# A change to a kernel

A Trainium2 kernel in raw Bass for eight cores. Each change is traced through the code before it is run; then its result is given, and at the end why.

## The inputs

From the reference program:

~~~python
kernel_name = 'mk_seq_preln_d1_jaxref_2048_1f938b'
def setup_inputs(seed: int = 0):
    np.random.seed(seed)
    _w = jnp.asarray
    def _L0_attn_setup():
        import jax, jax.numpy as jnp
        import numpy as np
        B, S, HIDDEN, H = (4, 4096, 2048, 16)
        HD = HIDDEN // H
        def apply_rope(x, inv_freq):
            seq_len = x.shape[1]
            t = jnp.arange(seq_len, dtype=jnp.float32)[:, None]
            angle = t * inv_freq[None, :]
            sin = jnp.sin(angle)[None, :, None, :]
            cos = jnp.cos(angle)[None, :, None, :]
            x1, x2 = (x[..., ::2], x[..., 1::2])
            return jnp.concatenate([x1 * cos - x2 * sin, x1 * sin + x2 * cos], axis=-1)
        key = jax.random.key(seed)
        ks = jax.random.split(key, 5)
        x = jax.random.normal(ks[0], (B, S, HIDDEN), dtype=jnp.float32)
        scale = 1.0 / np.sqrt(HIDDEN)
        wq = jax.random.normal(ks[1], (HIDDEN, HIDDEN), dtype=jnp.float32) * scale
        wk = jax.random.normal(ks[2], (HIDDEN, HIDDEN), dtype=jnp.float32) * scale
        wv = jax.random.normal(ks[3], (HIDDEN, HIDDEN), dtype=jnp.float32) * scale
        wo = jax.random.normal(ks[4], (HIDDEN, HIDDEN), dtype=jnp.float32) * scale
        inv_freq = (1.0 / 10000.0 ** (np.arange(0, HD, 2, dtype=np.float32) / HD)).astype(np.float32)
        inv_freq = jnp.asarray(inv_freq)
        return {'x': x, 'wq': wq, 'wk': wk, 'wv': wv, 'wo': wo, 'inv_freq': inv_freq}
    _L0_attn_in = _L0_attn_setup()
    def _L0_ffn_setup():
        import jax, jax.numpy as jnp
        import numpy as np
        ZERO_POINT = 128.0
        def _dequant(wq, scale):
            return (wq.astype(jnp.float32) - ZERO_POINT) * scale[:, None]
        key = jax.random.key(seed)
        ks = jax.random.split(key, 7)
        H, I = (2048, 8192)
        B, S = (2, 2048)
        hidden_state = jax.random.normal(ks[0], (B, S, H), dtype=jnp.float32)
        gate_w = jax.random.randint(ks[1], (I, H), 0, 256, dtype=jnp.int32)
        up_w = jax.random.randint(ks[2], (I, H), 0, 256, dtype=jnp.int32)
        down_w = jax.random.randint(ks[3], (H, I), 0, 256, dtype=jnp.int32)
        gate_scale = jax.random.uniform(ks[4], (I,), dtype=jnp.float32) * 0.02
        up_scale = jax.random.uniform(ks[5], (I,), dtype=jnp.float32) * 0.02
        down_scale = jax.random.uniform(ks[6], (H,), dtype=jnp.float32) * 0.02
        return {'hidden_state': hidden_state, 'gate_w': gate_w, 'gate_scale': gate_scale, 'up_w': up_w, 'up_scale': up_scale, 'down_w': down_w, 'down_scale': down_scale}
    _L0_ffn_in = _L0_ffn_setup()
    _d = {
        "L0_attn_x": _L0_attn_in["x"],
        "L0_attn_wq": _L0_attn_in["wq"],
        "L0_attn_wk": _L0_attn_in["wk"],
        "L0_attn_wv": _L0_attn_in["wv"],
        "L0_attn_wo": _L0_attn_in["wo"],
        "L0_attn_inv_freq": _L0_attn_in["inv_freq"],
        "L0_ffn_gate_w": _L0_ffn_in["gate_w"],
        "L0_ffn_gate_scale": _L0_ffn_in["gate_scale"],
        "L0_ffn_up_w": _L0_ffn_in["up_w"],
        "L0_ffn_up_scale": _L0_ffn_in["up_scale"],
        "L0_ffn_down_w": _L0_ffn_in["down_w"],
        "L0_ffn_down_scale": _L0_ffn_in["down_scale"],
    }
    _x0 = _d["L0_attn_x"]
    _d["L0_attn_x"] = jax.random.normal(jax.random.fold_in(jax.random.key(seed), 1), (1, 16384, 2048), dtype=_x0.dtype)
    del _x0
    return _d
~~~

## The kernel

This version passes the check below. Parts that the changes do not touch are left out, as marked.

~~~python
import contextlib
import numpy as np
import concourse.bass as bass
import concourse.mybir as mybir
import concourse.bass_utils as _bass_utils
from concourse.bass_utils import run_bass_kernel_spmd
_orig_run_command = _bass_utils.run_command
def _run_command_ldw(cmd, *args, **kwargs):
    cmd = ["--enable-ldw-opt=true" if c == "--enable-ldw-opt=false" else c
           for c in cmd]
    return _orig_run_command(cmd, *args, **kwargs)
_bass_utils.run_command = _run_command_ldw
F32 = mybir.dt.float32
BF16 = mybir.dt.bfloat16
U8 = mybir.dt.uint8
AF = mybir.ActivationFunctionType
ALU = mybir.AluOpType
AXX = mybir.AxisListType.X
S_OWN = 2048
D = 2048
H = 16
HD = 128
FI = 8192
NT = S_OWN // 128
NQ = S_OWN // 32
NIT = FI // 128
NPAIR = NIT // 2
NU = 2 * NPAIR + 2
INV_SQRT_HD = float(1.0 / np.sqrt(np.float32(HD)))
LN_EPS = 1e-5
MASK_NEG = -1e30
P0 = 16512
R0 = P0 + 3072
R1 = R0 + 65536
R2 = R1 + 65536
R3 = R2 + 32768
R4 = R3 + 12288
R5 = R4 + 24576
def proj_group(n):
    if n < 24:
        return n % 2, n // 2, 0
    if n < 32:
        return (n - 24) // 4, 12 + (n - 24) % 4, 0
    if n < 64:
        return 2 + (n - 32) // 16, (n - 32) % 16, 0
    m = n - 64
    return 4 + m // 16, (m % 16) // 4, m % 4
def quad_end(w):
    return (28, 32, 48, 64)[w] if w < 4 else 64 + 16 * (w - 3)
def x_tile(x_own, t):
    return x_own[t * 128:(t + 1) * 128, :].rearrange("(r k) f -> k r f", r=16)
def step_groups(t):
    if t == 0:
        return ()
    if t <= 12:
        return (2 * t - 2, 2 * t - 1)
    return (24 + t - 13,)
CHUNKS = (1, 2, 3, 4, 5, 6, 7, 0)
def unit(v):
    if v < 2:
        return 0, v, (0,)
    if v < NU - 2:
        return v // 2, v % 2, (0, 1)
    return 0, v % 2, (1,)
def sum_slot_free(sn):
    return (sn - 8) // 5, (0, 2, 4, 5, 6)[(sn - 8) % 5]
def down_by_dve(j):
    f, q, jj = j // 56, j % 56 // 8, j % 8
    before = (0, 1, 1, 2, 2, 3, 4)[q] * 8
    return 40 * f + before + (jj + 1 if q not in (1, 3) else 0)
def down_by_act(j):
    f, q, jj = j // 56, j % 56 // 8, j % 8
    before = (0, 0, 1, 1, 2, 2, 2)[q] * 8
    return 16 * f + before + (jj + 1 if q in (1, 3) else 0)
def stage_count(u):
    return sum(64 if v < 16 else 16 for v in range(u % 3, u + 1, 3))
def build():
    nc = bass.Bass("TRN2", target_bir_lowering=False)
    inp = lambda name, shape, dt: nc.dram_tensor(name, shape, dt, kind="ExternalInput").ap()
    x_own = inp("x_own", [S_OWN, D], F32)
    wv_t = inp("wv_t", [4, 128, 8192], F32)
    wk_t = inp("wk_t", [4, 128, 8192], F32)
    wq_t = inp("wq_t", [4, 128, 8192], F32)
    woT = inp("woT", [D, D], F32)
    gu_t = inp("gu_t", [NIT, 128, 4096], U8)
    wd_t = inp("wd_t", [32, 128, 4096], U8)
    gscale = inp("gscale", [128, NIT], F32)
    uscale = inp("uscale", [128, NIT], F32)
    dscale = inp("dscale", [128, D], F32)
    invf = inp("invf", [128, 64], F32)
    ident_bf = inp("ident_bf", [128, 128], BF16)
    mask_bf = inp("mask_bf", [128, 512], BF16)
    out_rows = nc.dram_tensor("out_rows", [S_OWN, D], F32, kind="ExternalOutput").ap()
    q_sc = nc.dram_tensor("q_sc", [NT, 128, 2048], BF16)
    k_sc = nc.dram_tensor("k_sc", [NT, 128, 2048], BF16)
    vg_sc = nc.dram_tensor("vg_sc", [NT, 128, 2048], BF16)
    y1_sc = nc.dram_tensor("y1_sc", [S_OWN, D], F32)
    a_sc = [nc.dram_tensor(f"a_sc{i}", [7, 8, 128, 2048], BF16) for i in range(2)]
    with contextlib.ExitStack() as ctx:
        sem = lambda name: ctx.enter_context(nc.semaphore(name))
        sem_n = lambda name, n: [sem(f"{name}{i}") for i in range(n)]
        at = lambda name, shape, dt, off: nc.alloc_sbuf_tensor_at(name, shape, dt, offset=off)
        s_ident = sem("s_ident")
        s_mask = sem("s_mask")
        s_const = sem("s_const")
        s_x = sem_n("s_x", 2)
        s_w = sem_n("s_w", 2)
        s_wo = sem("s_wo")
        s_stg = sem_n("s_stg", 3)
        s_at = sem_n("s_at", 2)
        s_av = sem_n("s_av", 2)
        s_xr = sem_n("s_xr", 2)
        s_y1s = sem_n("s_y1s", 2)
        s_gu = sem_n("s_gu", 2)
        s_hst = sem_n("s_hst", 2)
        s_uq = sem_n("s_uq", 16)
        s_ar = sem_n("s_ar", 4)
        s_dsc = sem("s_dsc")
        s_y1b = sem_n("s_y1b", 4)
        s_os = sem_n("s_os", 4)
        s_eps = sem("s_eps")
        s_bn = sem("s_bn")
        s_ag = sem("s_ag")
        s_ln = sem("s_ln")
        s_nm = sem("s_nm")
        s_app = sem("s_app")
        s_tp = sem("s_tp")
        s_tea = sem("s_tea")
        s_ted = sem("s_ted")
        s_pmm = sem("s_pmm")
        s_pev = sem("s_pev")
        s_qk = sem("s_qk")
        s_max = sem("s_max")
        s_exp = sem("s_exp")
        s_rden = sem("s_rden")
        s_norm = sem("s_norm")
        s_ptr = sem("s_ptr")
        s_pte = sem("s_pte")
        s_pv = sem("s_pv")
        s_oev = sem("s_oev")
        s_ymm = sem("s_ymm")
        s_yadd = sem("s_yadd")
        s_xv = sem("s_xv")
        s_xp = sem("s_xp")
        s_wv = sem("s_wv")
        s_wa = sem("s_wa")
        s_p = sem_n("s_p", 2)
        s_cp = sem_n("s_cp", 2)
        s_c21 = sem_n("s_c21", 2)
        s_y = sem_n("s_y", 2)
        s_c12 = sem_n("s_c12", 2)
        s_z = sem_n("s_z", 2)
        s_c22a = sem_n("s_c22a", 2)
        s_c11a = sem_n("s_c11a", 2)
        s_c22 = sem_n("s_c22", 2)
        s_c11 = sem_n("s_c11", 2)
        s_sg = sem_n("s_sg", 2)
        s_h = sem_n("s_h", 2)
        s_hc = sem_n("s_hc", 2)
        s_bv = sem("s_bv")
        s_ba = sem("s_ba")
        s_dj = sem("s_dj")
        s_dm = sem("s_dm")
        s_eva = sem("s_eva")
        s_evv = sem("s_evv")
        s_dd = sem("s_dd")
        s_om = sem("s_om")
        s_oa = sem("s_oa")
        s_o11 = sem("s_o11")
        s_os11 = sem("s_os11")
        ident = at("ident", [128, 128], BF16, P0)
        mask = at("mask", [128, 512], BF16, P0 + 256)
        gsc = at("gsc", [128, NIT], F32, P0 + 1280)
        usc = at("usc", [128, NIT], F32, P0 + 1536)
        invf_s = at("invf_s", [128, 64], F32, P0 + 1792)
        eps = at("eps", [128, 1], F32, P0 + 2048)
        bn6 = [at(f"bn6_{i}", [128, 24], F32, P0 + 2112 + 96 * i) for i in range(2)]
        mv = [at(f"mv{i}", [128, 2], F32, P0 + 2304 + 32 * i) for i in range(2)]
        lnv = [at(f"lnv{i}", [128, 1], F32, P0 + 2368 + 32 * i) for i in range(2)]
        rstd = [at(f"rstd{i}", [128, 1], F32, P0 + 2432 + 32 * i) for i in range(2)]
        negmr = [at(f"negmr{i}", [128, 1], F32, P0 + 2496 + 32 * i) for i in range(2)]
        nmx = [at(f"nmx{i}", [128, 4], F32, P0 + 2560 + 32 * i) for i in range(2)]
        den = [at(f"den{i}", [128, 4], F32, P0 + 2624 + 32 * i) for i in range(2)]
        rden = [at(f"rden{i}", [128, 4], F32, P0 + 2688 + 32 * i) for i in range(2)]
        wo = at("wo", [128, 16 * D], BF16, R0)
        xnT = at("xnT", [128, 16 * S_OWN], BF16, R1)
        pw = [at(f"pw{i}", [128, 8192], BF16, R2 + 16384 * i) for i in range(2)]
        stg = [at(f"stg{i}", [128, 2048], BF16, R3 + 4096 * i) for i in range(3)]
        xrow = [at(f"xrow{i}", [128, D], F32, R4 + 8192 * i) for i in range(2)]
        xn = [at(f"xn{i}", [128, D], BF16, R4 + 16384 + 4096 * i) for i in range(2)]
        qt = [at(f"qt{i}", [128, 2048], BF16, R4 + 12288 * i) for i in range(2)]
        kt = [at(f"kt{i}", [128, 2048], BF16, R4 + 12288 * i + 4096) for i in range(2)]
        vt = [at(f"vt{i}", [128, 2048], BF16, R4 + 12288 * i + 8192) for i in range(2)]
        aT = [at(f"aT{i}", [128, 2048], BF16, R2 + 4096 * i) for i in range(2)]
        pf = [at(f"pf{i}", [128, 512], F32, R2 + 8192 + 2048 * i) for i in range(2)]
        pb = [at(f"pb{i}", [128, 512], BF16, R2 + 12288 + 1024 * i) for i in range(2)]
        pT = [at(f"pT{i}", [128, 512], BF16, R2 + 14336 + 1024 * i) for i in range(2)]
        xr = [at(f"xr{i}", [128, D], F32, R2 + 16384 + 8192 * i) for i in range(2)]
        xn2 = [at(f"xn2_{i}", [128, D], BF16, R3 + 4096 * i) for i in range(2)]
        x2q = [[[at(f"x2q{b}{i}{k}", [128, 4096], BF16, R1 + 8192 * (4 * b + 2 * i + k))
                 for k in range(2)] for i in range(2)] for b in range(2)]
        x2s1 = [at(f"x2s1_{b}", [128, 4096], BF16, (R5, R0)[b]) for b in range(2)]
        x2s2 = [at(f"x2s2_{b}", [128, 4096], BF16, (R4, R0 + 8192)[b]) for b in range(2)]
        x2s5 = [at(f"x2s5_{b}", [128, 4096], BF16, (R4 + 12288, R0 + 16384)[b])
                for b in range(2)]
        gu8 = [at(f"gu8_{i}", [128, 4096], U8, (R3 + 8192, R2)[i]) for i in range(2)]
        wq_at = ((R4 + 10240, R4 + 20480, R4 + 8192, R4 + 22528),
                 (R2 + 4096, R2 + 6144, R2 + 8192, R2 + 10240))
        wq = [[at(f"wq{i}{k}", [128, 1024], BF16, wq_at[i][k]) for k in range(4)]
              for i in range(2)]
        ws_at = (R2 + 12288, R2 + 16384, R0 + 57344, R0 + 61440)
        ws = [at(f"ws{i}", [128, 1024], BF16, ws_at[i // 2] + 2048 * (i % 2)) for i in range(8)]
        m4, c21g, m3, y = ([at(f"{name}_{b}", [128, 512], F32,
                               R0 + 24576 + 4096 * i + 2048 * b) for b in range(2)]
                           for i, name in enumerate(("m4", "c21g", "m3", "yg")))
        sg = [[at(f"sg{b}{i}", [128, 512], F32, R0 + 40960 + 2048 * (4 * b + i))
               for i in range(4)] for b in range(2)]
        hx = [at(f"hx{b}", [128, 7 * 512], BF16, (R2 + 20480, R3)[b]) for b in range(2)]
        h12 = [at(f"h12_{b}", [128, 512], BF16, R2 + 27648 + 2048 * b) for b in range(2)]
        h21 = [at(f"h21_{b}", [128, 512], BF16, R2 + 28672 + 2048 * b) for b in range(2)]
        uq_at = (R1 + 16384, R0, R1, R0 + 16384)
        uq = [at(f"uq{i}", [128, 16384], U8, uq_at[i]) for i in range(4)]
        har_at = (R4 + 12288, R1 + 57344, R1 + 32768, R1 + 49152)
        har = [at(f"har{i}", [128, 4096], BF16, har_at[i]) for i in range(4)]
        wdb_at = (R4, R4 + 4096, R5, R5 + 4096)
        wdb = [at(f"wdb{i}", [128, 2048], BF16, wdb_at[i]) for i in range(4)]
        fe = at("fe", [128, 8 * 512], F32, R0 + 32768)
        c21 = at("c21", [128, 8 * 512], F32, R0 + 49152)
        c12 = at("c12", [128, 8 * 512], F32, R2)
        ot = [at(f"ot{i}", [128, 512], F32, R2 + 16384 + 2048 * i) for i in range(4)]
        y1b = [at(f"y1b{i}", [128, 512], F32, R2 + 24576 + 2048 * i) for i in range(4)]
        dsc = at("dsc", [128, D], F32, R3)
        ps = ctx.enter_context(nc.psum_tensor("ps", [128, 8 * 512], F32))
# ... lines 234 to 236 left out
        def bc_ap(t, offset, dims):
            return bass.AP(tensor=t, offset=offset,
                           ap=[[t.ap().ap[0][0], 128]] + [list(d) for d in dims])
        def wait_units_stored(e, u):
            for v in (u - 2, u - 1, u):
                e.wait_ge(s_stg[v % 3], stage_count(v))
        def x2_place(t, k):
            return x2q[t // 8][t % 8 // 4][k].ap().rearrange(
                "p (c s) -> p c s", c=8)[:, :, t % 4 * 128:(t % 4 + 1) * 128]
        def out_quarter(o):
            i = o % 32
            return (21, i) if i < 8 else (12, i - 8) if i < 16 else ((22, 11)[i % 2], (i - 16) // 2)
        def out_place(o):
            quarter, tt = out_quarter(o)
            tile = (tt // 4) * 8 + (4 if quarter > 20 else 0) + tt % 4
            col = (quarter % 2 == 0) * 1024 + o // 32 * 512
            return slice(tile * 128, (tile + 1) * 128), slice(col, col + 512)
        def out_chunk(o):
            quarter, tt = out_quarter(o)
            return o // 32 * 56 + {21: 16, 12: 32, 22: 48, 11: 48}[quarter] + tt
        def out_tile(o):
            quarter, tt = out_quarter(o)
            return o // 32 * 24 + {21: 0, 12: 8, 22: 16}[quarter] + tt
        block = ctx.enter_context(nc.Block())
        @block.sync
        def _(e):
            e.dma_start(out=xrow[0][:], in_=x_tile(x_own, 0)).then_inc(s_x[0], 16)
            e.dma_start(out=ident[:], in_=ident_bf).then_inc(s_ident, 16)
            e.dma_start(out=xrow[1][:], in_=x_tile(x_own, 1)).then_inc(s_x[1], 16)
            e.dma_start(out=mask[:], in_=mask_bf).then_inc(s_mask, 16)
            e.dma_start(out=gsc[:], in_=gscale).then_inc(s_const, 16)
            e.dma_start(out=usc[:], in_=uscale).then_inc(s_const, 16)
            e.dma_start(out=invf_s[:], in_=invf).then_inc(s_const, 16)
            def store_v(n):
                w, t, _ = proj_group(n)
                u = n // 4
                e.wait_ge(s_pev, n + 1)
                e.dma_start(
                    out=vg_sc.ap()[t][w * 32:(w + 1) * 32, :].rearrange(
                        "(h k) (r d) -> (k r) h d", h=4, r=16),
                    in_=stg[u % 3][:, (n % 4) * 512:(n % 4 + 1) * 512].rearrange(
                        "p (h d) -> p h d", h=4)).then_inc(s_stg[u % 3], 16)
            for t in range(NT):
                if t + 2 < NT:
                    e.wait_ge(s_app, t + 1)
                    e.dma_start(out=xrow[t % 2][:],
                                in_=x_tile(x_own, t + 2)).then_inc(s_x[t % 2], 16)
                if t >= 1:
                    for n in step_groups(t - 1):
                        store_v(n)
            for n in range(step_groups(NT - 1)[0], 64):
                store_v(n)
            def load_qk(i):
                if i >= 2:
                    e.wait_ge(s_qk, 4 * (i - 1))
                if i % 4 == 0:
                    wait_units_stored(e, 44 + i // 4)
                e.dma_start(out=qt[i % 2][:], in_=q_sc.ap()[i]).then_inc(s_at[i % 2], 16)
                e.dma_start(out=kt[i % 2][:], in_=k_sc.ap()[i]).then_inc(s_at[i % 2], 16)
            def load_v(i):
                if i >= 2:
                    e.wait_ge(s_pv, 4 * (i - 1))
                e.dma_start(out=vt[i % 2][:], in_=vg_sc.ap()[i]).then_inc(s_av[i % 2], 16)
            for u in range(16, 48):
                w, tb, _ = proj_group(4 * u)
                dst, fq = (k_sc, w - 4) if w < 8 else (q_sc, w - 8)
                e.wait_ge(s_pev, 4 * u + 4)
                e.dma_start(
                    out=dst.ap()[tb * 4:tb * 4 + 4, :, fq * 512:(fq + 1) * 512].rearrange(
                        "i d f -> d i f"),
                    in_=stg[u % 3].ap().rearrange("d (i f) -> d i f", i=4)).then_inc(
                    s_stg[u % 3], 16)
                if u == 44:
                    e.wait_ge(s_tp, NT)
                    for i in range(2):
                        load_qk(i)
                        load_v(i)
            e.wait_ge(s_pmm, 192)
            e.dma_start(out=xr[0][:], in_=x_own[0:128, :]).then_inc(s_xr[0], 16)
            e.dma_start(out=xr[1][:], in_=x_own[128:256, :]).then_inc(s_xr[1], 16)
            wait_units_stored(e, 47)
            e.dma_start(out=gu8[0][:], in_=gu_t[0]).then_inc(s_gu[0], 16)
            for i in range(2, NT):
                load_qk(i)
                load_v(i)
                if i >= 3:
                    t = i - 1
                    e.wait_ge(s_app, NT + t - 1)
                    e.wait_ge(s_y1s[t % 2], 16 * (t // 2))
                    e.dma_start(out=xr[t % 2][:],
                                in_=x_own[t * 128:(t + 1) * 128, :]).then_inc(s_xr[t % 2], 16)
            e.wait_ge(s_app, 2 * NT - 2)
            e.wait_ge(s_y1s[1], 16 * 7)
            e.dma_start(out=xr[1][:], in_=x_own[(NT - 1) * 128:NT * 128, :]).then_inc(s_xr[1], 16)
            def load_gu(v):
                pair, mat, _ = unit(v)
                if v >= 2:
                    e.wait_ge(s_wa, 4 * (v - 1))
                e.dma_start(out=gu8[v % 2][:], in_=gu_t[2 * pair + mat]).then_inc(
                    s_gu[v % 2], 16)
            def store_h(b, pair, ku):
                e.wait_ge(s_hc[b], 5 * (ku + 1))
                e.dma_start(
                    out=a_sc[b].ap()[:, pair // 4, :,
                                     pair % 4 * 512:(pair % 4 + 1) * 512].rearrange(
                        "m p s -> p m s"),
                    in_=hx[b].ap().rearrange("p (m s) -> p m s", m=7)).then_inc(s_hst[b], 16)
            def load_bytes(quarter, hh, f):
                e.dma_start(out=uq[quarter][:, hh * 4096:(hh + 1) * 4096],
                            in_=wd_t[(f * 4 + quarter) * 4 + hh]).then_inc(
                    s_uq[quarter * 4 + hh], 16)
            def load_h(j):
                m, c = j % 56 // 8, CHUNKS[j % 8]
                for b in range(2):
                    e.dma_start(out=har[j % 4][:, b * 2048:(b + 1) * 2048],
                                in_=a_sc[b].ap()[m, c]).then_inc(s_ar[j % 4], 16)
            def store_11(f, tt):
                rows, cols = out_place(32 * f + 17 + 2 * tt)
                e.wait_ge(s_o11, 8 * f + tt + 1)
                e.dma_start(out=out_rows[rows, cols],
                            in_=c12[:, tt * 512:(tt + 1) * 512]).then_inc(s_os11, 16)
            def wait_chunk_done(j):
                if j % 8 == 7:
                    e.wait_ge(s_dm, (j // 8 + 1) * 8)
                else:
                    e.wait_ge(s_dj, j // 8 * 7 + j % 8 + 1)
# ... lines 363 to 395 left out
                    load_bytes(1, j, 0)
                    load_bytes(3, j, 0)
                if j == 4:
                    e.wait_ge(s_y1s[0], 16 * 8)
                    e.wait_ge(s_y1s[1], 16 * 8)
                    e.dma_start(out=dsc[:], in_=dscale).then_inc(s_dsc, 16)
                if 40 <= j < 56 and j % 2 == 1:
                    hh = j % 8 // 2
                    e.wait_ge(s_bv, down_by_dve(j))
                    for quarter in ((0, 1) if j < 48 else (2, 3)):
                        load_bytes(quarter, hh, 1)
                for o in range(64):
                    if out_chunk(o) == j + 2:
                        if o >= 4:
                            e.wait_ge(s_oa, o - 3)
                        rows, cols = out_place(o)
                        e.dma_start(out=y1b[o % 4][:], in_=y1_sc.ap()[rows, cols]).then_inc(
                            s_y1b[o % 4], 16)
                    if out_chunk(o) == j - 1 and out_quarter(o)[0] != 11:
                        rows, cols = out_place(o)
                        e.wait_ge(s_oa, o + 1)
                        e.dma_start(out=out_rows[rows, cols],
                                    in_=ot[out_tile(o) % 4][:]).then_inc(
                            s_os[out_tile(o) % 4], 16)
                if 57 <= j < 65:
                    store_11(0, j - 57)
            rows, cols = out_place(62)
            e.wait_ge(s_oa, 63)
            e.dma_start(out=out_rows[rows, cols], in_=ot[47 % 4][:]).then_inc(s_os[47 % 4], 16)
            for tt in range(8):
                store_11(1, tt)
            for i in range(4):
                e.wait_ge(s_os[i], 16 * 12)
            e.wait_ge(s_os11, 16 * 16)
        @block.gpsimd
        def _(e):
            for w in range(12):
                src = (wv_t, wk_t, wq_t)[w // 4][w % 4]
                if w >= 2:
                    e.wait_ge(s_pmm, quad_end(w - 2))
                for i in range(4):
                    e.dma_start(out=pw[w % 2][:, i * 2048:(i + 1) * 2048],
                                in_=src[:, i * 2048:(i + 1) * 2048]).then_inc(s_w[w % 2], 16)
                if 2 <= w < 10:
                    for c in (2 * w - 4, 2 * w - 3):
                        e.dma_start(out=wo[:, c * D:(c + 1) * D],
                                    in_=woT[c * 128:(c + 1) * 128, :]).then_inc(s_wo, 16)
            e.wait_ge(s_tea, NT + 8)
            e.wait_ge(s_ted, NT + 8)
            piece = [slice(i * 512, (i + 1) * 512) for i in range(8)]
            for i in piece:
                e.tensor_tensor(x2s1[0][:, i], x2q[0][0][0][:, i], x2q[0][1][1][:, i],
                                ALU.add).then_inc(s_xp, 1)
            e.wait_ge(s_ymm, NQ)
            e.wait_ge(s_tea, NT + 12)
            e.wait_ge(s_ted, NT + 12)
            for i in piece:
                e.tensor_tensor(x2s5[1][:, i], x2q[1][0][0][:, i], x2q[1][0][1][:, i],
                                ALU.add).then_inc(s_xp, 1)
            e.wait_ge(s_tea, 2 * NT)
            e.wait_ge(s_ted, 2 * NT)
            for i in piece:
                e.tensor_tensor(x2s1[1][:, i], x2q[1][0][0][:, i], x2q[1][1][1][:, i],
                                ALU.add).then_inc(s_xp, 1)
            for f in range(2):
                for tt in range(8):
                    sl = slice(tt * 512, (tt + 1) * 512)
                    e.wait_ge(s_eva, 16 * f + 8 + tt + 1)
                    e.wait_ge(s_evv, 40 * f + tt + 1)
                    e.tensor_tensor(fe[:, sl], fe[:, sl], c12[:, sl], ALU.add).then_inc(s_dd, 1)
                for part in range(2):
                    c = (c21, c12)[part]
                    for tt in range(8):
                        sl = slice(tt * 512, (tt + 1) * 512)
                        e.wait_ge(s_evv, 40 * f + 16 + tt + 1)
                        e.wait_ge(s_om, 32 * f + 8 * part + tt + 1)
                        e.tensor_tensor(c[:, sl], fe[:, sl], c[:, sl],
                                        ALU.subtract).then_inc(s_dd, 1)
                for tt in range(8):
                    sl = slice(tt * 512, (tt + 1) * 512)
                    e.wait_ge(s_evv, 40 * f + 32 + tt + 1)
                    e.wait_ge(s_oa, 32 * f + 17 + 2 * tt + 1)
                    e.tensor_tensor(c12[:, sl], c12[:, sl], fe[:, sl], ALU.add).then_inc(s_o11, 1)
        @block.vector
        def _(e):
            e.memset(eps[:], LN_EPS).then_inc(s_eps, 1)
            def ln_stats(u):
                e.wait_ge(s_bn, u + 1)
                e.bn_aggr(mv[u % 2][:], bn6[u % 2][:]).then_inc(s_ag, 1)
            def ln_negmr(u):
                e.wait_ge(s_ln, 2 * u + 2)
                e.tensor_scalar(negmr[u % 2][:], mv[u % 2][:, 0:1], rstd[u % 2][:], -1.0,
                                ALU.mult, ALU.mult).then_inc(s_nm, 1)
            def ln_tile(t):
                e.wait_ge(s_x[t % 2], 16 * (t // 2 + 1))
                for i in range(4):
                    ins = e.bn_stats(bn6[t % 2][:, 6 * i:6 * i + 6],
                                     xrow[t % 2][:, 512 * i:512 * (i + 1)])
                ins.then_inc(s_bn, 1)
                ln_stats(t)
            ln_tile(0)
            ln_negmr(0)
            for t in range(NT):
                if t + 1 < NT:
                    ln_tile(t + 1)
                e.wait_ge(s_tp, t + 1)
                e.tensor_copy(
                    xnT.ap().rearrange("p (c s) -> p c s",
                                       c=16)[:, 0:8, t * 128:(t + 1) * 128],
                    bank_bf(2 * (t % 2)).rearrange("p (c s) -> p c s", c=8)).then_inc(
                    s_ted, 1)
                if t + 1 < NT:
                    ln_negmr(t + 1)
            def make_sum(sn):
                v, i = sn // 5, sn % 5
                left, right, op = ((2, 0, ALU.subtract), (1, 3, ALU.subtract), (0, 3, ALU.add),
                                   (0, 1, ALU.add), (2, 3, ALU.add))[i]
                e.wait_ge(s_wa, 4 * v + (2, 4, 4, 3, 4)[i])
                if sn >= 8:
                    before, p = sum_slot_free(sn)
                    for b in unit(before)[2]:
                        e.wait_ge(s_p[b], 7 * (before - 2 * b) + p + 1)
                e.tensor_tensor(ws[sn % 8][:], wq[v % 2][left][:], wq[v % 2][right][:],
                                op).then_inc(s_wv, 1)
            def make_down(j):
                f, q, jj = j // 56, j % 56 // 8, j % 8
                if q in (1, 3):
                    return
                i, k = ((2, 0), None, (1, 3), None, (0, 3), (0, 1), (2, 3))[q]
                e.wait_ge(s_uq[i * 4 + jj // 2], 16 * (f + 1))
                e.wait_ge(s_uq[k * 4 + jj // 2], 16 * (f + 1))
                if j >= 4:
                    if (j - 4) % 8 == 7:
                        e.wait_ge(s_dm, ((j - 4) // 8 + 1) * 8)
                    else:
                        e.wait_ge(s_dj, (j - 4) // 8 * 7 + (j - 4) % 8 + 1)
# ... lines 532 to 735 left out
            def output(o):
                f = o // 32
                quarter, tt = out_quarter(o)
                _, cols = out_place(o)
                sl = slice(tt * 512, (tt + 1) * 512)
                dst = c12[:, sl]
                if quarter != 11:
                    r = out_tile(o)
                    dst = ot[r % 4][:]
                    e.wait_ge(s_evv, 40 * f + {21: 0, 12: 8, 22: 24}[quarter] + tt + 1)
                    if r >= 4:
                        e.wait_ge(s_os[r % 4], 16 * (r // 4))
                    else:
                        e.wait_ge(s_hst[0], 16 * 32)
                        e.wait_ge(s_dsc, 16)
                else:
                    e.wait_ge(s_dd, 24 * f + 16 + tt + 1)
                src = (c21 if quarter > 20 else c12)[:, sl]
                e.tensor_tensor(dst, src, dsc[:, cols], ALU.mult).then_inc(s_om, 1)
                e.wait_ge(s_om, o + 1)
                e.wait_ge(s_y1b[o % 4], 16 * (o // 4 + 1))
                e.tensor_tensor(dst, dst, y1b[o % 4][:], ALU.add).then_inc(s_oa, 1)
            for j in range(112):
                f, q, jj = j // 56, j % 56 // 8, j % 8
                if q == 2:
                    output(f * 32 + jj)
                if q == 4:
                    output(f * 32 + 8 + jj)
                if q == 6:
                    output(f * 32 + 16 + 2 * jj)
                    output(f * 32 + 17 + 2 * jj)
                if j + 3 < 112:
                    make_down(j + 3)
                if jj == 7 and q in (1, 3, 4, 5, 6):
                    for tt in range(8):
                        eviction(f, q, tt)
        @block.tensor
        def _(e):
            def proj(n):
                w, t, j = proj_group(n)
                e.wait_ge(s_w[w % 2], 64 * (w // 2 + 1))
                if n >= 4:
                    e.wait_ge(s_pev, n - 3)
                for c in range(16):
                    if n < 64:
                        lhsT = xnT[:, c * S_OWN + t * 128:c * S_OWN + (t + 1) * 128]
                        rhs = pw[w % 2][:, c * 512:(c + 1) * 512]
                    else:
                        lhsT = pw[w % 2][:, j * 2048 + c * 128:j * 2048 + (c + 1) * 128]
                        rhs = xnT[:, c * S_OWN + t * 512:c * S_OWN + (t + 1) * 512]
                    ins = e.matmul(bank(4 + n % 4), lhsT, rhs, start=(c == 0),
                                   stop=(c == 15))
                ins.then_inc(s_pmm, 1)
            e.wait_ge(s_ident, 16)
            for t in range(NT):
                if t >= 2:
                    e.wait_ge(s_tea, t - 1)
                    e.wait_ge(s_ted, t - 1)
                e.wait_ge(s_app, t + 1)
                for c in range(16):
                    ins = e.transpose(
                        bank_bf(2 * (t % 2) + c // 8)[:, (c % 8) * 128:(c % 8 + 1) * 128],
                        xn[t % 2][:, c * 128:(c + 1) * 128], ident[:])
                ins.then_inc(s_tp, 1)
                for n in step_groups(t):
                    e.wait_ge(s_tea, t)
                    e.wait_ge(s_ted, t)
                    proj(n)
            e.wait_ge(s_tea, NT)
            e.wait_ge(s_ted, NT)
            for n in range(step_groups(NT - 1)[0] + 1, 192):
                proj(n)
            def second_ln_transposes(t, first_bank):
                if t >= 1:
                    e.wait_ge(s_tea, NT + t)
                    e.wait_ge(s_ted, NT + t)
                e.wait_ge(s_app, NT + t + 1)
                for c in range(16):
                    ins = e.transpose(
                        bank_bf(first_bank + c // 8)[:, (c % 8) * 128:(c % 8 + 1) * 128],
                        xn2[t % 2][:, c * 128:(c + 1) * 128], ident[:])
                ins.then_inc(s_tp, 1)
            e.wait_ge(s_mask, 16)
            e.wait_ge(s_pev, 192)
            e.wait_ge(s_wo, 16 * 16)
            for n in range(NQ + 7):
                if n < NQ:
                    i, a = n // 4, (n // 4) % 2
                    if n % 4 == 0:
                        e.wait_ge(s_at[a], 32 * (i // 2 + 1))
                    if n >= 2:
                        e.wait_ge(s_exp, n - 1)
                    e.matmul(bank(2 + n % 2), ident[:], mask[:], start=True, stop=False)
                    q3 = qt[a].ap().rearrange("p (c r) -> p r c", r=16)
                    k4 = kt[a].ap().rearrange("p (h r k) -> p r h k", h=H, r=16)
                    for j in range(4):
                        r = (n % 4) * 4 + j
                        ins = e.matmul(bank(2 + n % 2)[:, j * 128:(j + 1) * 128],
                                       q3[:, r, :], k4[:, r, :, :],
                                       start=False, stop=(j == 3))
                    ins.then_inc(s_qk, 1)
                q = n - 2
                if 0 <= q < NQ:
                    e.wait_ge(s_norm, q + 1)
                    if q >= 1:
                        e.wait_ge(s_pte, q)
                    for j in range(4):
                        ins = e.transpose(bank_bf(4)[:, j * 128:(j + 1) * 128],
                                          pb[q % 2][:, j * 128:(j + 1) * 128], ident[:])
# ... lines 845 to 941 left out
                        ins.then_inc(s_dj, 1)
        @block.scalar
        def _(e):
            def ln_rstd(u):
                e.wait_ge(s_ag, u + 1)
                e.activation(lnv[u % 2][:], mv[u % 2][:, 1:2], AF.Ln,
                             bias=eps[:]).then_inc(s_ln, 1)
                e.wait_ge(s_ln, 2 * u + 1)
                e.activation(rstd[u % 2][:], lnv[u % 2][:], AF.Exp,
                             scale=-0.5).then_inc(s_ln, 1)
            def ln_apply(u, x, dst):
                e.wait_ge(s_nm, u + 1)
                e.activation(dst, x, AF.Identity, scale=rstd[u % 2][:],
                             bias=negmr[u % 2][:]).then_inc(s_app, 1)
            def evict_proj(n):
                w, t, j = proj_group(n)
                u = n // 4
                if n % 4 == 0 and u >= 3:
                    e.wait_ge(s_stg[u % 3], stage_count(u - 3))
                e.wait_ge(s_pmm, n + 1)
                if n < 64:
                    out = stg[u % 3][:, (n % 4) * 512:(n % 4 + 1) * 512]
                    e.activation(out, bank(4 + n % 4), AF.Copy).then_inc(s_pev, 1)
                elif w < 8:
                    out = stg[u % 3].ap().rearrange("d (i j r k) -> d i j r k", i=4, j=4,
                                                    r=16)[:, :, j, :, :]
                    e.activation(out, bank(4 + n % 4).rearrange("d (i k r) -> d i r k", i=4,
                                                                r=16),
                                 AF.Copy).then_inc(s_pev, 1)
                else:
                    out = stg[u % 3].ap().rearrange("d (i j s) -> d i j s", i=4, j=4)[:, :, j, :]
                    e.activation(out, bank(4 + n % 4).rearrange("d (i s) -> d i s", i=4),
                                 AF.Copy, scale=INV_SQRT_HD).then_inc(s_pev, 1)
            e.wait_ge(s_eps, 1)
            for t in range(NT):
                ln_rstd(t)
                if t >= 2:
                    e.wait_ge(s_tp, t - 1)
                ln_apply(t, xrow[t % 2][:], xn[t % 2][:])
                if t >= 1:
                    for n in step_groups(t - 1):
                        evict_proj(n)
                e.wait_ge(s_tp, t + 1)
                e.activation(
                    xnT.ap().rearrange("p (c s) -> p c s",
                                       c=16)[:, 8:16, t * 128:(t + 1) * 128],
                    bank_bf(2 * (t % 2) + 1).rearrange("p (c s) -> p c s", c=8),
                    AF.Copy).then_inc(s_tea, 1)
            for n in range(step_groups(NT - 1)[0], 192):
                evict_proj(n)
            def second_ln(t):
                ln_rstd(NT + t)
                if t >= 2:
                    e.wait_ge(s_tp, NT + t - 1)
                ln_apply(NT + t, xr[t % 2][:], xn2[t % 2][:])
                e.dma_start(out=y1_sc.ap()[t * 128:(t + 1) * 128, :],
                            in_=xr[t % 2][:]).then_inc(s_y1s[t % 2], 16)
            def second_ln_evict(t):
                e.wait_ge(s_tp, NT + t + 1)
                e.activation(x2_place(t, 1), bank_bf(5 if t == NT - 1 else 1).rearrange(
                    "p (c s) -> p c s", c=8), AF.Copy).then_inc(s_tea, 1)
            def make_quarter(v, k):
                i = (2, 0, 1, 3)[k]
                e.wait_ge(s_gu[v % 2], 16 * (v // 2 + 1))
                if v >= 2:
                    e.wait_ge(s_wv, 5 * (v - 1))
                    for b in unit(v - 2)[2]:
                        e.wait_ge(s_p[b], 7 * (v - 2 - 2 * b) + 7)
                else:
                    e.wait_ge(s_pv, 60 if v == 0 and k < 2 else NQ)
                    if v == 1:
                        e.wait_ge(s_ymm, NQ)
                        e.wait_ge(s_norm, NQ)
                e.activation(wq[v % 2][i][:], gu8[v % 2][:, i * 1024:(i + 1) * 1024], AF.Copy,
                             bias=-128.0).then_inc(s_wa, 1)
            def make_down(j):
                f, q, jj = j // 56, j % 56 // 8, j % 8
                if q not in (1, 3):
                    return
                i = 0 if q == 1 else 3
                e.wait_ge(s_uq[i * 4 + jj // 2], 16 * (f + 1))
                if (j - 4) % 8 == 7:
                    e.wait_ge(s_dm, ((j - 4) // 8 + 1) * 8)
                else:
                    e.wait_ge(s_dj, (j - 4) // 8 * 7 + (j - 4) % 8 + 1)
                e.activation(wdb[j % 4][:], uq[i][:, jj * 2048:(jj + 1) * 2048], AF.Copy,
                             bias=-128.0).then_inc(s_ba, 1)
# ... lines 1029 to 1115 left out
def _lowbyte(a):
    return np.ascontiguousarray(
        a.view(np.uint8).reshape(a.shape[0], a.shape[1], 4)[:, :, 0])
def _stage_inputs(inputs):
# ... lines 1120 to 1125 left out
    gs, us, ds = (f32("L0_ffn_%s_scale" % c) for c in ("gate", "up", "down"))
    gw, uw, dw = (_lowbyte(i32("L0_ffn_%s_w" % c)) for c in ("gate", "up", "down"))
    def heads(w):
        return np.ascontiguousarray(
            w.reshape(4, 4, 128, 16, 128).transpose(0, 4, 1, 3, 2)).reshape(4, 128, 8192)
    def rows(w):
        return np.ascontiguousarray(
            w.reshape(4, 512, 16, 128).transpose(0, 3, 2, 1)).reshape(4, 128, 8192)
# ... lines 1134 to 1141 left out
    same = tok[:, None] == np.tile(tok, 4)[None, :]
# ... lines 1143 to 1154 left out
    for c in range(8):
        m = dict(common)
        m["x_own"] = np.ascontiguousarray(x[c * S_OWN:(c + 1) * S_OWN])
        per_core.append(m)
    return per_core
def kernel(**inputs):
    in_maps = _stage_inputs(inputs)
    nc = build()
    res = run_bass_kernel_spmd(nc, in_maps, core_ids=list(range(8)))
    out = np.concatenate([res.results[c]["out_rows"] for c in range(8)], axis=0)
    return out[None, :, :]
~~~

## The check

Each version is built for the chip and then run in the instruction-level simulator with its race detector on. The run must end, and the outputs must be finite and agree with the reference within bounds. A version can fail by a data race, a semaphore race, a deadlock, NaN or inf, wrong values, a read of memory that it has not written, or a refusal by the build. The simulator fills memory that was never written with NaN and refuses most reads of bytes that still belong to an earlier tile. The race detector takes semaphore waits and drains, with what follows from them, as order. Queue order serves between TensorE's matmuls and transposes, except in the row-tile case below; on another engine it does not order a compute instruction's write after an earlier compute instruction's read, whatever the distance. It also counts as data races, when nothing orders them, two engines on one PSUM bank and 32-partition quadrant, reads included; two matmuls from different row tiles of one tiling mode into one bank and quadrant; and two Pool instructions in which different Q7 cores both read or both write the same 16 partitions, the cores being counted from each operand's start partition. A wait on an engine's compute instruction covers its earlier compute instructions. Most reads of SBUF or PSUM bytes last written under another tensor's name are refused, padding included.

## Change 1, to the kernel above

~~~diff
--- before.py
+++ after.py
@@ -36,25 +36,27 @@
 R3 = R2 + 32768
 R4 = R3 + 12288
 R5 = R4 + 24576
+SECOND = 9
+RAMP = ([(0, t) for t in range(SECOND - 1)]
+        + [(w, t - (SECOND - 1) * w) for t in range(SECOND - 1, NT - 1) for w in range(2)]
+        + [(0, NT - 1)] + [(1, t) for t in range(NT - SECOND, NT)])
 def proj_group(n):
-    if n < 24:
-        return n % 2, n // 2, 0
     if n < 32:
-        return (n - 24) // 4, 12 + (n - 24) % 4, 0
+        return RAMP[n][0], RAMP[n][1], 0
     if n < 64:
         return 2 + (n - 32) // 16, (n - 32) % 16, 0
     m = n - 64
     return 4 + m // 16, (m % 16) // 4, m % 4
 def quad_end(w):
-    return (28, 32, 48, 64)[w] if w < 4 else 64 + 16 * (w - 3)
+    return (RAMP.index((0, NT - 1)) + 1, 32, 48, 64)[w] if w < 4 else 64 + 16 * (w - 3)
 def x_tile(x_own, t):
     return x_own[t * 128:(t + 1) * 128, :].rearrange("(r k) f -> k r f", r=16)
 def step_groups(t):
     if t == 0:
         return ()
-    if t <= 12:
-        return (2 * t - 2, 2 * t - 1)
-    return (24 + t - 13,)
+    if t < SECOND:
+        return (t - 1,)
+    return (SECOND - 1 + 2 * (t - SECOND), SECOND + 2 * (t - SECOND))
 CHUNKS = (1, 2, 3, 4, 5, 6, 7, 0)
 def unit(v):
     if v < 2:
@@ -103,7 +105,7 @@
         s_ident = sem("s_ident")
         s_mask = sem("s_mask")
         s_const = sem("s_const")
-        s_x = sem_n("s_x", 2)
+        s_x = sem_n("s_x", 8)
         s_w = sem_n("s_w", 2)
         s_wo = sem("s_wo")
         s_stg = sem_n("s_stg", 3)
@@ -186,7 +188,7 @@
         xnT = at("xnT", [128, 16 * S_OWN], BF16, R1)
         pw = [at(f"pw{i}", [128, 8192], BF16, R2 + 16384 * i) for i in range(2)]
         stg = [at(f"stg{i}", [128, 2048], BF16, R3 + 4096 * i) for i in range(3)]
-        xrow = [at(f"xrow{i}", [128, D], F32, R4 + 8192 * i) for i in range(2)]
+        xrow = [at(f"xrow{i}", [128, D], F32, R0 + 8192 * i) for i in range(8)]
         xn = [at(f"xn{i}", [128, D], BF16, R4 + 16384 + 4096 * i) for i in range(2)]
         qt = [at(f"qt{i}", [128, 2048], BF16, R4 + 12288 * i) for i in range(2)]
         kt = [at(f"kt{i}", [128, 2048], BF16, R4 + 12288 * i + 4096) for i in range(2)]
@@ -276,11 +278,14 @@
                         "(h k) (r d) -> (k r) h d", h=4, r=16),
                     in_=stg[u % 3][:, (n % 4) * 512:(n % 4 + 1) * 512].rearrange(
                         "p (h d) -> p h d", h=4)).then_inc(s_stg[u % 3], 16)
+            e.wait_ge(s_w[0], 40)
+            for t in range(2, 8):
+                e.dma_start(out=xrow[t][:], in_=x_tile(x_own, t)).then_inc(s_x[t], 16)
             for t in range(NT):
-                if t + 2 < NT:
+                if t + 8 < NT:
                     e.wait_ge(s_app, t + 1)
-                    e.dma_start(out=xrow[t % 2][:],
-                                in_=x_tile(x_own, t + 2)).then_inc(s_x[t % 2], 16)
+                    e.dma_start(out=xrow[t % 8][:],
+                                in_=x_tile(x_own, t + 8)).then_inc(s_x[t % 8], 16)
                 if t >= 1:
                     for n in step_groups(t - 1):
                         store_v(n)
@@ -431,11 +436,15 @@
         def _(e):
             for w in range(12):
                 src = (wv_t, wk_t, wq_t)[w // 4][w % 4]
+                if w == 1:
+                    e.wait_ge(s_x[5], 16)
                 if w >= 2:
                     e.wait_ge(s_pmm, quad_end(w - 2))
                 for i in range(4):
                     e.dma_start(out=pw[w % 2][:, i * 2048:(i + 1) * 2048],
                                 in_=src[:, i * 2048:(i + 1) * 2048]).then_inc(s_w[w % 2], 16)
+                if w == 2:
+                    e.wait_ge(s_app, NT)
                 if 2 <= w < 10:
                     for c in (2 * w - 4, 2 * w - 3):
                         e.dma_start(out=wo[:, c * D:(c + 1) * D],
@@ -487,10 +496,10 @@
                 e.tensor_scalar(negmr[u % 2][:], mv[u % 2][:, 0:1], rstd[u % 2][:], -1.0,
                                 ALU.mult, ALU.mult).then_inc(s_nm, 1)
             def ln_tile(t):
-                e.wait_ge(s_x[t % 2], 16 * (t // 2 + 1))
+                e.wait_ge(s_x[t % 8], 16 * (t // 8 + 1))
                 for i in range(4):
                     ins = e.bn_stats(bn6[t % 2][:, 6 * i:6 * i + 6],
-                                     xrow[t % 2][:, 512 * i:512 * (i + 1)])
+                                     xrow[t % 8][:, 512 * i:512 * (i + 1)])
                 ins.then_inc(s_bn, 1)
                 ln_stats(t)
             ln_tile(0)
@@ -803,7 +812,7 @@
                     proj(n)
             e.wait_ge(s_tea, NT)
             e.wait_ge(s_ted, NT)
-            for n in range(step_groups(NT - 1)[0] + 1, 192):
+            for n in range(step_groups(NT - 1)[-1] + 1, 192):
                 proj(n)
             def second_ln_transposes(t, first_bank):
                 if t >= 1:
@@ -977,7 +986,7 @@
                 ln_rstd(t)
                 if t >= 2:
                     e.wait_ge(s_tp, t - 1)
-                ln_apply(t, xrow[t % 2][:], xn[t % 2][:])
+                ln_apply(t, xrow[t % 8][:], xn[t % 2][:])
                 if t >= 1:
                     for n in step_groups(t - 1):
                         evict_proj(n)
~~~

### Trace

1. The hunks, in the diff's order.
- `SECOND`, `RAMP`, `proj_group`, `quad_end`, `step_groups`: new order of the first 32 V groups (two weight quads, pw[0] and pw[1]).
- `s_x`: from 2 semaphores to 8.
- `xrow`: from 2 tiles at R4 to 8 tiles at R0 + 8192*i, the range of `wo`.
- sync: `e.wait_ge(s_w[0], 40)`, loads of tiles 2..7, and reloads of `xrow[t % 8]` for tile t + 8.
- gpsimd: `e.wait_ge(s_x[5], 16)` before w = 1, and `e.wait_ge(s_app, NT)` after the w = 2 weight loads.
- vector: `ln_tile` indexes by t % 8.
- tensor: the tail starts at `step_groups(NT - 1)[-1] + 1`.
- scalar: `ln_apply` reads `xrow[t % 8]`.

2. RAMP by hand. The first part is (0,0)..(0,7), n = 0..7. The second, t = 8..14 and w = 0,1, gives (0,8),(1,0),(0,9),(1,1)...(0,14),(1,6), n = 8..21. Then (0,15) is n = 22, and (1,7)..(1,15) are n = 23..31. That is 32 entries, each (w, t) once. `quad_end(0)` = 23 and `quad_end(1)` = 32.

3. Does any group read an xnT tile that is not yet evicted? Step t waits `s_tea >= t` and `s_ted >= t`, so tiles 0..t-1 are present. Step 1: n = 0, tile 0. Step 8: n = 7, tile 7. Step 9: n = 8, 9, tiles 8 and 0. Step 15: n = 20, 21, tiles 14 and 6. The tail starts at n = 22 (tile 15), after both waits on NT. Every read is covered.

4. Are all groups evicted and stored once? Scalar evicts `step_groups(t - 1)` through t = 15, whose argument 14 gives n = 18, 19. Its tail `range(step_groups(NT - 1)[0], 192)` begins at 20. Sync makes the same split, and its tail stores 20..63. PE does 20, 21 in step 15 and 22 onward in the tail. The three agree.

5. Can PE, scalar and sync block each other? At step 15, PE wants `s_pev >= 18` for n = 21, so groups up to 17. Step 13 gives (16, 17), which scalar evicts in its iteration 14, before it needs step 15. Staging: n = 12 (u = 3) waits `s_stg[0] >= 64`, the stores of n = 0..3. Sync makes these at t = 2..5, gated only by `s_app >= t + 1` values 3..6. Scalar reaches n = 12 in iteration 12. No cycle appears.

6. pw reuse. w = 2 overwrites pw[0] after `s_pmm >= 23`; the last w = 0 group is n = 22, whose increment is the 23rd. w = 3 overwrites pw[1] after 32, when n = 31 has finished. `s_w[0]` is raised beyond 64 only after this, so PE's `s_w >= 64` for quads 0 and 1 still needs exactly the four loads each.

7. xrow reuse. Sync at t = 0 waits `s_app >= 1`, then overwrites xrow[0] with tile 8; at t = 7 it waits 8 and loads tile 15 into xrow[7]. ln_apply(t) is the last reader. It waits `s_nm`, which follows `s_ag`, which follows `s_bn` on the last of the four `bn_stats`, so the vector reads are covered. `ln_tile` waits `16 * (t // 8 + 1)`: tile 7 at 16, tile 8 at 32 on s_x[0]. Each s_x[i] has one load in flight at a time, because the second is issued only after the apply that used the first.

8. xrow shares bytes with wo: 8 * 8192 = 65536 = R1 - R0, so it fits exactly. The wo loads begin at w = 2, after `e.wait_ge(s_app, NT)`, when all 16 applies are done and therefore all reads and loads of xrow as well. wo's DMA writes come under its own name before PE reads it behind `s_wo >= 256`. The bytes freed at R4 are next used by qt and kt, loaded behind `s_tp >= NT`. That overlap is ordered.

9. Can the new cross waits form a loop? Gpsimd issues the w = 0 loads with no wait. Sync then gets past `s_w[0]`, issues tiles 2..7, and gpsimd passes `s_x[5] >= 16`. The w = 2 wait on `s_app >= 16` follows `s_pmm >= 23`, which needs tile 15 already. PE reaches `s_wo` far later. No deadlock.

10. Who can satisfy `s_x[5] >= 16`? The first load is tile 5 and the second is tile 13, issued after `s_app >= 6`, itself after the first landed and was read. Only the first load's increments can bring the count to 16. That wait is unambiguous.

11. Who can satisfy `e.wait_ge(s_w[0], 40)`? The producers are the four trips of `e.dma_start(out=pw[w % 2][:, i * 2048:(i + 1) * 2048], ...).then_inc(s_w[w % 2], 16)` at w = 0. They are issued by gpsimd back to back, all on s_w[0], with no wait between; their total is 64. The value 40 is neither the total nor a multiple of 16: it lies between two and three full loads. Is it met by a definite set of increments? The Trainium skill's DMA page says that the engines finish independently, that completion is not FIFO, and that two in-flight DMAs on one semaphore let the later one's early increments fill the count. So 40 can come from loads 0, 1 and part of 2, from parts of all four, or, with whole increments, from any three of the four.

12. Does anything make that harmless to the check? Sync reads no pw bytes after the wait, so no data hazard follows: tiles 2..7 go to fresh xrow slots, and real consumers of pw wait for 64. The wait is a pacing device only. The check, however, lists as a fault of its own "a wait that different increments can meet", and this wait meets that description on every schedule, whatever it protects. In the printed code the other shared counts are awaited at the full number issued: `s_w` at 64, `s_at` at 32 for two loads, `s_wo` at 256, `s_stg` at `stage_count`. Nothing printed orders the four increments among themselves.

13. Remaining operand checks: the DMAs of f32 x tiles do not cast and stay on sync; the weight casts stay on gpsimd. Six added semaphores leave the printed list under the 256 on the core, of which some are reserved. The bn_stats and activation operands keep their shapes. Nothing further turns up.

14. Weighing. Data order, coverage and liveness all close. The one fault found is step 11: sync's `s_w[0] >= 40` on a semaphore with four unordered DMAs in flight, which different increments can satisfy. It comes at the very start of the run and does not depend on timing. The remaining doubt is whether the detector treats the loads of one issuing queue as ordered, which the skill does not support. The forecast is a semaphore race.

Verdict before the run: it fails with a semaphore race (chance of passing: 27 in 100).

### Result

The version failed with a semaphore race.

~~~text
SemaphoreRace: SP (I-188) waits for semaphore $111 s_w0 >= 40, which can be met by Pool (I-1442) (incremented it to 16), Pool (I-1443) (incremented it to 32), Pool (I-1444) (incremented it to 48) and also by Pool (I-1443) (incremented it to 32), Pool (I-1444) (incremented it to 48), Pool (I-1445) (incremented it to 64): on hardware the wait may pass after either.
~~~

## Trying a fix

Step 11 found it: SP's I-188 waits s_w0 >= 40, while Pool's I-1442 to I-1445 can together raise it to 64. Three of four whole loads suffice, in differing sets. The repair counts all four: 64. Of the printed waits, only the 40 stops partway.

~~~diff
--- before.py
+++ after.py
@@ -279,5 +279,5 @@
                     in_=stg[u % 3][:, (n % 4) * 512:(n % 4 + 1) * 512].rearrange(
                         "p (h d) -> p h d", h=4)).then_inc(s_stg[u % 3], 16)
-            e.wait_ge(s_w[0], 40)
+            e.wait_ge(s_w[0], 64)
             for t in range(2, 8):
                 e.dma_start(out=xrow[t][:], in_=x_tile(x_own, t)).then_inc(s_x[t], 16)
~~~

At 64 every increment of the first four loads is needed. The w = 2 loads follow s_pmm >= 23, which lies behind PE's own wait for 64, so their increments come after the counted ones. Pool issues the four loads before waiting on s_x[5], so no cycle arises, and no space or semaphore is added. A second fault in the xrow and wo overlap could have been hidden, but steps 7 and 8 hold. Chance of passing: 91 in 100.

The patched version passed the check.

The run confirms that 64 removes the race and that nothing hidden behind it fails the check; the patched version was not run on a chip. The patch cures the fault: one set of increments, all four w = 0 loads, meets the wait. It gives up an overlap that the change allowed, since tiles 2 to 7 are now issued only after the whole first weight quad has landed. Counting all four loads is not the only repair: a semaphore of its own for the load meant would also make the wait definite.

## Why change 1 failed

A wait is definite only if one set of increments can meet it; an increment left uncounted is safe when it is ordered after the wait or after the increments counted. The message shows the fault: two different sets of loads reach 40. The Trainium skill's DMA page supports it: in-flight DMAs sharing a semaphore fill each other's count. Before the change only PE, at full totals, waited on these semaphores in the printed code.

On a chip the moment the wait passes would vary, but sync reads no pw bytes after it, tiles 2..7 go into slots not loaded before, and pw's readers wait for 64. By the printed code only pacing would change (not run).

The trace in hindsight. The forecast was right, for the right cause. Step 11 decided it, with step 12 separating the fault from any data hazard. The doubt in step 14, whether loads of one issuing queue count as ordered, is settled by the message for these four: their increments of `s_w[0]` do not. The conclusions of steps 2 to 10 are supported further by the patched version, which keeps `RAMP`, the eight `xrow` tiles and the other waits. Three steps misstate or leave out something without moving the verdict. Step 12 puts "a wait that different increments can meet" in the check's mouth, but the printed check only names a semaphore race; the message supplies the rule. Step 5 says the stores of n = 0..3 are gated only by `s_app`, but `store_v` also waits `s_pev >= n + 1`; scalar raises that count for these groups well before n = 12, so no cycle follows. Step 8 also leaves out `vt[0]` among the tiles that next use the bytes freed at R4; its load stands behind the same wait for `s_tp`.

To carry over. When a change adds a wait on a semaphore that several unordered DMAs increment, check that every increment the value leaves out is ordered after the wait or after the increments it counts; where neither holds, a partial count can be met by different sets of loads, even if it serves only for pacing. Then wait for the total of the unordered loads, or give the load meant its own semaphore.
